# A change to a kernel

A Trainium2 kernel in raw Bass. Each change is traced through the code before it is run; then its result is given, and at the end why.

## The inputs

From the reference program:

~~~python
kernel_name = 'mk_xattn_ffn_d1_seqx_r4_b57ee9'
~~~

The reference program's inputs, by name, type and shape:

~~~text
x: float32 [32, 256, 256]
ctx_1024: float32 [32, 256, 256]
fside_Bx1xSxS2_0: float32 [32, 1, 256, 256]
L0_xattn_Wq: float32 [1024, 256]
L0_xattn_Wk: float32 [1024, 256]
L0_xattn_Wv: float32 [1024, 256]
L0_xattn_Wo: float32 [256, 1024]
L0_ffn_input_ids: int32 [2, 128]
L0_ffn_gate_w: float32 [16, 256]
L0_ffn_gate_b: float32 [16]
L0_ffn_w13: float32 [16, 256, 256]
L0_ffn_w2: float32 [16, 256, 128]
L0_ffn_w13_s: float32 [256, 256]
L0_ffn_w2_s: float32 [256, 128]
~~~

## The kernel

This version passes the check below. Parts that the changes do not touch are left out, as marked.

~~~python
from contextlib import ExitStack
import concourse.bass as bass
from concourse import mybir
F32 = mybir.dt.float32
F32R = mybir.dt.float32r
U32 = mybir.dt.uint32
I32 = mybir.dt.int32
BF16 = mybir.dt.bfloat16
ALU = mybir.AluOpType
ACT = mybir.ActivationFunctionType
AXX = mybir.AxisListType.X
P = 128
EPS = 1e-5
TOPK = 4
ROUTE_SCALE = 2.5
BIG = 3.0e38
DMA = 16
N_EXPERTS = 16
ATTENTION_WIDTH = 1024
# ... lines 20 to 26 stand in the diff
SET_BATCHES = 2
SET_TILES = SET_BATCHES * BATCH_TILES
SETS = GROUP_START[-1] // SET_BATCHES
GROUP_SETS = [n // SET_BATCHES for n in GROUP_BATCHES]
FIRST_SET = [start // SET_BATCHES for start in GROUP_START]
EARLY_SETS = SETS - 2
CLEAR_ROWS = 2 * P
def group_of(s):
    return sum(s >= start for start in FIRST_SET[1:GROUPS])
def units_filled(s):
    rows = (s - FIRST_SET[group_of(s)] + 1) * SET_BATCHES * BATCH_TOKENS * TOPK
    return ((rows + N_EXPERTS * (P - 1)) // P + 1) // 2
PAIRS_OF = [units_filled(FIRST_SET[g + 1] - 1) for g in range(GROUPS)]
TABLE_COLUMNS = [-(-2 * pairs // P) for pairs in PAIRS_OF]
ROUND_TO_TILE = float(P * 2 ** 23)
QUAD_TILES = 4
ROUND_DOWN_TILE = 1.5 * P * 2 ** 23
# ... lines 44 to 59 left out
    def tile(self, n):
        return self.tiles[n % self.size]
# ... lines 62 to 65 left out
def f32(ap):
    return ap.bitcast(F32)
# ... lines 68 to 71 left out
class Shared:
    def __init__(self, ctx, nc, B, S, D, n_exp):
# ... lines 74 to 82 left out
        self.slot = sb("slot", [P, B * S // P, TOPK], U32)
        self.weight = sb("weight", [P, B * S // P, TOPK])
# ... lines 85 to 90 left out
        self.s_xnout = [sem(f"s_xnout{i}") for i in range(2)]
        self.s_ident, self.s_gate = sem("s_ident"), sem("s_gate")
        wv_at = -(-nc.sbuf_base // 32) * 32
        self.wv = [sb("wv" + part, [P, D // P, ATTENTION_WIDTH], F32R) for part in ("_hi", "_lo")]
        at = -(-nc.sbuf_base // 32) * 32
        self.wqk = [sb(n, [P, D // P, ATTENTION_WIDTH], F32R) for n in ("wq_hi", "wq_lo", "wk_hi", "wk_lo")]
        self.s_weights = [sem(f"s_weights{i}") for i in range(N_EXPERTS)]
        block = 4 * TOPK * D
        self.blocks = [nc.alloc_sbuf_tensor_at(f"block{n}", [P, TOPK * D], F32, offset=at + n * block)[:, :]
                       for n in range(len(self.wqk) * D // P * ATTENTION_WIDTH // (TOPK * D))]
# ... lines 101 to 116 left out
        self.xn_rows = nc.dram_tensor("xn_rows", [EARLY, S, D], F32, kind="Internal").ap()
        self.router = Router(ctx, nc, self)
# ... lines 119 to 130 left out
    def clears_of(self, s):
        return units_filled(s) - (0 if s in FIRST_SET else units_filled(s - 1))
    def cleared_here(self, eng, s):
        eng.wait_ge(self.s_zero[s % 2], DMA * sum(self.clears_of(n) for n in range(s % 2, s + 1, 2)))
    def scattered_here(self, eng, b):
        g = sum(b >= start for start in GROUP_START[1:GROUPS])
        turns = (b - GROUP_START[g]) // 2 + 1
        eng.wait_ge(self.s_scat[g][b % 2], BATCH_TILES * TOPK * DMA * turns)
class Router:
    LEAD = N_EXPERTS // 2
    def __init__(self, ctx, nc, shared):
# ... lines 142 to 145 left out
        self.shared = shared
# ... lines 147 to 149 left out
        self.topf = sb("topf", [P, SET_TILES, TOPK])
        self.onehot = [sb(f"onehot{n}", [P, SET_TILES, TOPK, N_EXPERTS], BF16) for n in range(2)]
        self.mask = sb("mask", [P, SET_TILES + 1, N_EXPERTS], BF16)
        self.halves = sb("halves", [P, SET_TILES, 2, N_EXPERTS], BF16)
        self.prod = sb("prod", [P, SET_TILES, TOPK, N_EXPERTS])
        self.taken = sb("taken", [P, SET_TILES, TOPK])
# ... lines 156 to 163 left out
        self.found = sb("found", [P, SET_TILES, TOPK, N_EXPERTS])
        self.spot = [sb(f"spot{n}", [P, SET_TILES * TOPK]) for n in range(4)]
# ... lines 166 to 179 left out
    def choose(self, dve, s, k):
# ... lines 181 to 192 left out
        elif k in (3, 4):
# ... lines 194 to 196 left out
        elif k in (5, 6):
# ... lines 198 to 200 left out
        elif k == 7:
            self.chain.done(dve.tensor_copy(self.topf[:, :, :], self.topi[:, :, 0:TOPK]))
        elif k == 8:
            if s >= 2:
                dve.wait_ge(self.s_slot, s - 1)
            self.chain.done(dve.tensor_tensor(
                onehot, self.shared.iota[:, :].unsqueeze(1).unsqueeze(1).broadcast_to([P, SET_TILES, TOPK, N_EXPERTS]),
                self.topf[:, :, :].unsqueeze(3).broadcast_to([P, SET_TILES, TOPK, N_EXPERTS]), ALU.is_equal))
# ... lines 209 to 213 left out
        elif k == 11:
            self.chain.done(dve.tensor_tensor(self.prod[:, :, :, :], onehot,
                                              sc[:, :, :].unsqueeze(2).broadcast_to([P, SET_TILES, TOPK, N_EXPERTS]), ALU.mult))
# ... lines 217 to 222 left out
        else:
            dve.scalar_tensor_tensor(self.shared.weight[:, SET_TILES * s:SET_TILES * (s + 1), :], self.taken[:, :, :], ROUTE_SCALE,
                                     self.wrec[:, :].unsqueeze(2).broadcast_to([P, SET_TILES, TOPK]), ALU.mult,
# ... lines 226 to 243 left out
    PLACE_STEPS = 23
    def place(self, eng, chain, s, k):
        opens = s in FIRST_SET
# ... lines 247 to 256 left out
        if k == 0:
            if not opens:
                chain.done(eng.tensor_tensor(self.over[:, :], count, room, ALU.subtract))
        elif k == 1:
            chain.done(eng.tensor_scalar(self.over[:, :], count if opens else self.over[:, :], P / 2 - 0.5, ROUND_TO_TILE, ALU.add, ALU.add))
        elif k == 2:
            chain.done(eng.tensor_scalar(need, self.over[:, :], ROUND_TO_TILE, float(P) if opens else 0.0, ALU.subtract, ALU.max))
# ... lines 264 to 276 left out
        elif k == 8:
            chain.done(eng.tensor_tensor(fresh, ends, need if opens else self.used[:, :], ALU.subtract))
        elif k == 9:
            if not opens:
                chain.done(eng.tensor_tensor(gap, following, fresh, ALU.subtract))
                chain.done(eng.tensor_tensor(within, for_tiles(room), rank, ALU.subtract))
        elif k == 10:
            chain.done(eng.tensor_tensor(rank, rank, for_tiles(fresh), ALU.add))
            chain.done(eng.tensor_tensor(room, need if opens else self.used[:, :], count, ALU.subtract))
            if not opens:
                chain.done(eng.tensor_scalar(within, within, 0.0, 1.0, ALU.max, ALU.min))
                chain.done(eng.tensor_scalar(kept, need, 1.0, 1.0, ALU.min, ALU.subtract))
# ... lines 289 to 293 left out
        elif k == 12:
            if not opens:
                chain.done(eng.tensor_tensor(rank, rank, within, ALU.add))
                chain.done(eng.tensor_tensor(following, following, kept, ALU.subtract))
        elif k == 13:
            chain.done(eng.tensor_tensor(found[:, :, :, :], self.onehot[s % 2][:, :, :, :],
                                         rank.unsqueeze(2).broadcast_to([P, SET_TILES, TOPK, N_EXPERTS]), ALU.mult))
        elif k in (14, 15, 16):
            half = N_EXPERTS >> (k - 13)
            chain.done(eng.tensor_tensor(found[:, :, :, 0:half], found[:, :, :, 0:half], found[:, :, :, half:2 * half], ALU.add))
        elif k == 17:
            chain.done(eng.tensor_tensor(spot.rearrange("p (t j) -> p t j", j=TOPK), found[:, :, :, 0], found[:, :, :, 1], ALU.add))
# ... lines 306 to 309 left out
        elif k == 19:
            chain.done(eng.tensor_scalar(tile, tile, ROUND_DOWN_TILE, 1.0 / P - QUAD_TILES, ALU.subtract, ALU.mult))
            chain.done(eng.tensor_scalar(quad, quad, ROUND_DOWN_QUAD, 1.0 - 1.0 / P, ALU.subtract, ALU.mult))
# ... lines 313 to 319 left out
    def tabulate(self, dve, g):
        ends = self.ends[:, FIRST_SET[g]:FIRST_SET[g + 1], :].rearrange("p s e -> p (s e)")
# ... lines 322 to 324 left out
        dve.wait_ge(self.s_slot, FIRST_SET[g + 1])
        for q in range(TABLE_COLUMNS[g]):
# ... lines 327 to 333 left out
            self.chain.done(dve.tensor_scalar(back, turn, ROUND_DOWN_EXPERTS, -1.0, ALU.subtract, ALU.mult))
            self.chain.here(dve)
            at = sum(TABLE_COLUMNS[:g]) + q
            last = dve.tensor_scalar(self.shared.ended[:, at:at + 1], back, count, None, ALU.add)
            if q < TABLE_COLUMNS[g] - 1:
                self.chain.done(last)
        last.then_inc(self.s_ended, 1)
def attention_phase(nc, shared, *operands):
    shared.attention_operands = operands
def emit_attention(nc, shared, ident_dram, gate_wT, gate_b, iota, x, ctxT, mask, wqT, wkT, wvT, woT, x2, w13_sT, w2_sT, w13T, w2T):
    B, S, D = x.shape
    INNER = wqT.shape[1]
    DH = 64
    H = INNER // DH
    NT = S // P
    NK = D // P
    NP = H // 2
    NE = INNER // P
    G = B * H
# ... lines 353 to 363 stand in the diff
    RANK_STEP = 10
    RANKS_AT = [(SET_BATCHES * s + SET_BATCHES + 2) * H + RANK_STEP for s in range(EARLY_SETS)]
# ... lines 366 to 390 stand in the diff
    FIRST_CLEAR = 3
    with ExitStack() as ctx:
        def sb(name, shape, dt=F32):
            return ctx.enter_context(nc.sbuf_tensor(name, shape, dt))
        def sem(name):
            return ctx.enter_context(nc.semaphore(name))
        def pair_of(name, shape):
            return sb(name + "_hi", shape, F32R), sb(name + "_lo", shape, F32R)
        assert INNER == ATTENTION_WIDTH
        wq, wk = shared.wqk[0:2], shared.wqk[2:4]
        wv = shared.wv
        wo = pair_of("wo", [P, NE, D])
        CW = NT * S
        def slice_rows(w, k):
            return w[k * P:(k + 1) * P, :] if w is wqT else w.rearrange("(p k) n -> p k n", p=P)[:, k, :]
        chunks = [(slice_rows(w, k)[:, c:c + CW], [part[:, k, c:c + CW] for part in parts])
                  for c in range(0, INNER, CW) for w, parts in ((wkT, wk), (wqT, wq), (wvT, wv)) for k in range(NK)]
        EC = CW // D
        chunks += [(woT[c * P:(c + EC) * P, :].rearrange("(k p) n -> p k n", p=P), [part[:, c:c + EC, :] for part in wo])
# ... lines 410 to 420 left out
        c_in = Ring(sb, sem, "c_in", 2, [P, NK, S], F32)
# ... lines 422 to 426 left out
        cT = [pair_of(f"cT{i}", [P, NK, S]) for i in range(2)]
        V = sb("V", [P, NT, NP, 4, DH], F32R)
        att = pair_of("att", [P, NE, S])
        att_sum = [sb(f"att_sum{i}", [P, S]) for i in range(2)]
        K_HI, Q_HI, K_LO, Q_LO = range(4)
# ... lines 432 to 436 left out
        PT = [pair_of(f"PT{i}", [P, NT, S]) for i in range(PT_RING)]
        ways = shared.rows.tiles[:2] + x_in.tiles[2:0:-1] + E + [c_in.tiles[1], m_in.tiles[1]]
# ... lines 439 to 462 left out
        s_bn2, s_agg2, s_veps2, s_rstd2, s_xn2 = (sem(n) for n in ("s_bn2", "s_agg2", "s_veps2", "s_rstd2", "s_xn2"))
# ... lines 464 to 473 left out
        s_pj, s_hi, s_pjfree = sem("s_pj"), sem("s_hi"), sem("s_pjfree")
# ... lines 475 to 478 left out
        s_chi, s_clo = sem("s_chi"), sem("s_clo")
        uses, number = {}, {}
        def use(step, what):
            number[what] = len(number)
            uses.setdefault(step, []).append(what)
# ... lines 484 to 486 left out
        for g in range(G - H + WO_STEPS[-1] + 1):
            b, h = divmod(g, H)
            if g < G and g // 2 + QK_LEAD < G // 2:
                use(g, ("kq"[g % 2], g // 2 + QK_LEAD))
            for part, at in enumerate(WO_STEPS):
                n, late = divmod(g - at, H)
                if late == 0 and 0 <= n < B:
                    use(g, ("wo", n, part))
            if h == XT_STEP and b + 1 < B:
                use(g, ("xT", b + 1))
            if h == RT_STEP and 0 <= b - 2 < EARLY:
                use(g, ("rT", b - 2))
            ends = b - 2 == EARLY - 1
            if 0 <= b - 2 < EARLY and h == LG_STEP - (END_STEPS if ends else 0):
                use(g, ("lg", b - 2))
            if 0 <= b - 2 < EARLY and h == LT_STEP - (END_STEPS - 1 if ends else 0) and ((b - 2) % SET_BATCHES == SET_BATCHES - 1 or ends):
                use(g, ("lt", (b - 2) // SET_BATCHES))
            if g in RANKS_AT:
                use(g, ("rk", RANKS_AT.index(g)))
            for part, at in enumerate(V_STEPS):
                n, late = divmod(g - at, H)
                if late == 0 and n < B and (n or at >= 0):
                    use(g, ("v", n, part))
                if g == part and at < 0:
                    use(g, ("v", 0, part))
        steps = range(max(uses) + 1)
        def start_up(weight, part):
# ... lines 514 to 516 left out
            part(first[0])
            for i in range(K_HERE[0], Q_HERE[0]):
                weight(i)
            for what in first[1:]:
                part(what)
# ... lines 522 to 524 left out
        assert len(V_STEPS) == 2 * NT == len(WO_STEPS)
# ... lines 526 to 533 left out
        def _(sp):
            def load_x(n):
                if n < B:
                    if n >= x_in.size:
                        sp.wait_ge(s_x2out[n % x_in.size], DMA * (n // x_in.size))
                        sp.wait_ge(s_xn2, NT * (min(n - x_in.size, EARLY - 1) + 1))
                    sp.dma_start(x_in.tile(n)[:, :, :], x[n].rearrange("(p t) d -> p t d", p=P)).then_inc(x_in.sem(n), DMA)
            def load_context(n):
                if n < B:
                    if n >= c_in.size:
                        sp.wait_ge(s_clo, n - c_in.size + 1)
                    elif n:
                        sp.wait_ge(s_wlo, ways.index(c_in.tile(n)) + 1)
                    sp.dma_start(c_in.tile(n)[:, :, :], ctxT[n].rearrange("(p k) s -> p k s", p=P)).then_inc(c_in.sem(n), DMA)
            def load_mask(n):
                if n < B:
                    if n >= 2:
                        sp.wait_ge(s_max, H * (n - 1))
                    elif n:
                        sp.wait_ge(s_wlo, ways.index(m_in.tile(n)) + 1)
# ... lines 554 to 562 left out
            def stack(pair):
                src, to = qk_sp[qk_buf(pair)], qk_st[pair % 2]
                sp.wait_ge(s_pjfree, number[("q", pair)] + 1)
# ... lines 566 to 573 left out
            def store(b):
                sp.wait_ge(s_pjfree, number[("wo", b, WO_LAST)] + 1)
# ... lines 576 to 585 left out
            def store_normed(b):
                sp.wait_ge(s_xn2, NT * (b + 1))
                sp.dma_start(shared.xn_rows[b].rearrange("(p t) d -> p t d", p=P), xn2[b % 2][:, :, :]).then_inc(
                    shared.s_xnout[b % 2], DMA)
            def load_normed(b):
                sp.wait_ge(shared.s_xnout[b % 2], DMA * (b // 2 + 1))
# ... lines 592 to 604 left out
            sp.wait_ge(s_wlo, ways.index(x_in.tile(1)) + 1)
# ... lines 606 to 611 left out
            for g in steps:
                b, h = divmod(g, H)
# ... lines 614 to 623 left out
                if h == XN_OUT_STEP and 0 <= b - 2 < EARLY:
# ... lines 625 to 627 left out
                if g == SHARED_STEP - 6:
                    sp.wait_ge(s_clo, B)
                    for m, source in ((0, w13_sT.rearrange("(k p) n -> p k n", p=P)), (1, w2_sT)):
                        to = c_in.tiles[m][:, 0, :] if m else c_in.tiles[m][:, :, :]
                        sp.dma_start(to, source).then_inc(shared.s_sw, DMA)
                    sp.wait_ge(s_pj, number[("xT", B - 1)] + 1)
                    sp.dma_start(xn[:, :, :], shared.xn_rows[0].rearrange("(p t) d -> p t d", p=P)).then_inc(shared.s_first_rows, DMA)
                if g == WEIGHTS_STEP - 4:
                    sp.wait_ge(s_pj, number[("v", B - 1, 2 * NT - 1)] + 1)
                    for n in range(2):
                        shared.load_weights(sp, n, w13T, w2T)
                if 0 <= g - WEIGHTS_STEP < 4:
                    sp.wait_ge(s_pj, number[("q", B * NP - 1)] + 1)
                    for n in range(2 * (g - WEIGHTS_STEP) + 2, 2 * (g - WEIGHTS_STEP) + 4):
                        shared.load_weights(sp, n, w13T, w2T)
                if h == CM_STEP:
                    load_context(b + 1)
                    load_mask(b + 1)
                if h == WO_STEPS[-1] - H and b:
                    store(b - 1)
                    load_x(b + 2)
        @block.gpsimd
        def _(pool):
            pool.memset(mhalf[:, :], -0.5).then_inc(s_const, 1)
            pool.wait_ge(s_const, 1)
            for i in range(2):
                for a in range(2):
                    pool.memset(f32(qk_st[i][half(1 - a), a, K_LO, :]), 0.0).then_inc(s_qkz, 1)
            pool.wait_ge(s_qkz, 4)
            pool.memset(shared.ones[:, :], 1.0).then_inc(s_ones, 1)
            pool.wait_ge(s_ones, 1)
            pool.iota(rowcol[:, :], [[1, P]], base=0, channel_multiplier=-1,
                      allow_small_or_imprecise_dtypes=True).then_inc(s_iota, 1)
            pool.iota(shared.tile_at[:, :], [[P * P, max(TABLE_COLUMNS)]], base=0, channel_multiplier=P,
# ... lines 662 to 675 stand in the diff
                pool.tensor_tensor(att[1][:, j, :], att_sum[pair % 2][:, :], f32(att[0][:, j, :]), ALU.subtract).then_inc(s_attlo, 1)
            def inverse_std(b):
                pool.wait_ge(s_agg, b + 1)
                pool.tensor_scalar(veps[:, :], mv[:, :, 1], EPS, None, ALU.add).then_inc(s_veps, 1)
                pool.wait_ge(s_veps, b + 1)
                pool.tensor_tensor(rstd[:, :], veps[:, :], mhalf[:, :], ALU.pow).then_inc(s_rstd, 1)
            def inverse_std2(b):
                pool.wait_ge(s_agg2, b + 1)
# ... lines 684 to 695 stand in the diff
                g = sum(b >= start for start in GROUP_START[1:GROUPS])
                if t + j == 0:
                    if b % SET_BATCHES == 0:
                        pool.wait_ge(router.s_slot, b // SET_BATCHES + 1)
                        shared.cleared_here(pool, b // SET_BATCHES)
                    sv.wait(pool, b)
                pool.indirect_dma_start(
# ... lines 703 to 709 stand in the diff
                    i = wo_weight(g)
                    hi, lo = chunks[i][1]
                    pool.wait_ge(s_whi, i + 1)
                    pool.tensor_tensor(lo, staged(i), f32(hi), ALU.subtract).then_inc(s_olo, 1)
                n = g - SUM_LAG
                if n >= 0 and n % 2:
                    att_lo(n // 2)
                pool.wait_ge(s_exp, g + 1)
                pool.wait_ge(s_rinv, g + 1)
                e, r = E[g % E_RING], g % E_RING
# ... lines 720 to 733 stand in the diff
                    router.place(pool, router.placing, s, k)
                if g in scatter_at:
                    scatter(*scatter_at[g])
            for pair in range((G - SUM_LAG) // 2, G // 2):
                att_lo(pair)
        @block.tensor
        def _(pe):
            def bank(what):
                n = number[what]
                if n >= 2:
                    pe.wait_ge(s_pjfree, n - 1)
                return pj[n % 2]
            def fill(what):
                kind, n = what[0], what[1]
                ps = bank(what)
                if kind == "xT":
# ... lines 750 to 754 left out
                elif kind == "rT":
# ... lines 756 to 760 left out
                elif kind == "lg":
                    if n == 0:
                        pe.wait_ge(s_gatelo, 1)
                    pe.wait_ge(s_pjfree, number[("rT", n)] + 1)
                    for k in range(NK):
                        for part in range(2):
                            last = pe.matmul(ps[:, 0:S], gate[:, k, :, :].rearrange("p c n -> p (c n)"), xrT[part][:, k, :],
                                             start=k + part == 0, stop=k == NK - 1 and part == 1)
                elif kind == "lt":
                    pe.wait_ge(s_pjfree, number[("lg", min((n + 1) * SET_BATCHES, EARLY) - 1)] + 1)
                    last = pe.transpose(ps[:, 0:P], lgT[:, :], ident[:, :])
                elif kind == "rk":
                    last = router.ranks(pe, n, ps)
                elif kind == "v":
                    pe.wait_ge(s_clo, n + 1)
                    half_at, t = divmod(what[2], NT)
                    if n == 0 and t == 0:
                        pe.wait_ge(s_wlo, V_HERE[half_at])
                    for k in range(NK):
                        last = split_products(
                            pe, ps[:, :], [c[:, k, t * P:(t + 1) * P] for c in cT[n % 2]],
                            [w[:, k, half_at * 512:(half_at + 1) * 512] for w in wv], k == 0, k == NK - 1)
                elif kind == "q":
                    b, j = divmod(n, NP)
                    if b == 0 and j % (NP // 2) == 0:
                        pe.wait_ge(s_wlo, Q_HERE[2 * j // NP])
                    pe.wait_ge(s_pjfree, number[("xT", b)] + 1)
# ... lines 788 to 791 left out
                elif kind == "k":
                    b, j = divmod(n, NP)
                    if b == 0 and j % (NP // 2) == 0:
                        pe.wait_ge(s_wlo, K_HERE[2 * j // NP])
                    pe.wait_ge(s_clo, b + 1)
                    for k in range(NK):
                        last = split_products(
                            pe, ps[:, 0:S], [w[:, k, j * P:(j + 1) * P] for w in wk],
                            [c[:, k, :] for c in cT[b % 2]], k == 0, k == NK - 1)
                else:
                    if n == 0:
                        pe.wait_ge(s_olo, W_O - W_V)
                    half_at, t = divmod(what[2], NT)
# ... lines 805 to 809 left out
                last.then_inc(s_pj, 1)
            def scores(g):
                pair, a = divmod(g, 2)
# ... lines 813 to 816 left out
                for t in range(NT):
                    at = slice(t * P, (t + 1) * P)
                    pe.matmul(pS[g % 2][:, t, :], stacked[:, a, Q_HI, at], stacked[:, a, K_HI, :], start=True, stop=False)
                    last = pe.matmul(pS[g % 2][:, t, :], plain[:, Q_HI, at], stacked[:, a, K_LO, :], start=False, stop=True)
# ... lines 821 to 830 left out
            def values(g):
                pair, a = divmod(g, 2)
                b, j = divmod(pair, NP)
                pe.wait_ge(s_ptlo, g + 1)
                if a == 0 and j % (NP // 2) == 0:
                    pe.wait_ge(s_pjfree, number[("v", b, NT - 1 if j == 0 else 2 * NT - 1)] + 1)
                if g >= 2:
                    pe.wait_ge(s_sum, g - 1)
                for k in range(NT):
                    for part in range(2):
                        last = pe.matmul(pV[g % 2][:, 0:S], V[:, k, j, 2 * a:2 * a + 2, :],
                                         PT[g % PT_RING][part][:, k, :], start=k + part == 0, stop=k == NT - 1 and part == 1)
# ... lines 843 to 846 left out
            for g in steps:
                if 0 <= g < G:
# ... lines 849 to 852 left out
                if 0 <= g - T_LAG < G:
# ... lines 854 to 856 left out
                if 0 <= g - PV_LAG < G:
# ... lines 858 to 861 left out
        def _(act):
# ... lines 863 to 865 left out
            def hi_part(what):
# ... lines 867 to 869 left out
                act.wait_ge(s_pj, number[what] + 1)
                ps = pj[number[what] % 2]
                if kind == "xT":
                    if n >= 2:
                        act.wait_ge(s_pj, number[("q", (n - 1) * NP - 1)] + 1)
                    last = act.activation(xnT[n % 2][0][:, :, :], ps[:, :].rearrange("p (k s) -> p k s", k=NK), ACT.Copy)
                elif kind == "rT":
                    if n:
                        act.wait_ge(s_pj, number[("lg", n - 1)] + 1)
                    last = act.activation(xrT[0][:, :, :], ps[:, :].rearrange("p (k s) -> p k s", k=NK), ACT.Copy)
                elif kind == "v":
                    half_at, t = divmod(what[2], NT)
                    if n and t == 0:
                        act.wait_ge(s_PV, (n - 1) * H + (half_at + 1) * H // 2)
# ... lines 884 to 892 left out
            for g in steps:
# ... lines 894 to 898 left out
                if 0 <= n < G:
# ... lines 900 to 908 left out
                if 0 <= n < G:
                    pair, a = divmod(n, 2)
# ... lines 911 to 918 left out
                if 0 <= m < G:
# ... lines 920 to 925 left out
                if 0 <= n < G and n % 2:
                    pair = n // 2
                    b, j = divmod(pair, NP)
                    act.wait_ge(s_sum, n + 1)
                    if b and j % (NP // 2) == 0:
                        act.wait_ge(s_pj, number[("wo", b - 1, NT - 1 if j == 0 else WO_LAST)] + 1)
                    act.activation(att[0][:, j, :], att_sum[pair % 2][:, :], ACT.Copy).then_inc(s_atthi, 1)
                if g == H:
# ... lines 934 to 936 left out
                if g == SHARED_STEP:
                    act.wait_ge(s_pj, number[("v", B - 1, 2 * NT - 1)] + 1)
                    act.wait_ge(shared.s_sw, 2 * DMA)
                    act.activation(shared.sw13[0][:, :, 0:2 * EXPERT_WIDTH], c_in.tiles[0][:, :, :], ACT.Copy)
                    act.activation(shared.sw13[0][:, :, 2 * EXPERT_WIDTH:], shared.gate[:, :, :], ACT.Copy)
                    act.activation(shared.sw2[0], c_in.tiles[1][:, 0, :], ACT.Copy).then_inc(shared.s_swhi, 1)
                if g in SET_FROM:
                    t = SET_FROM.index(g)
                    act.wait_ge(s_pjfree, number[("lt", t)] + 1)
                    router.exponentials(act, t)
            act.activation(shared.warm[:, :], shared.gate_b[:, 0:1], ACT.Silu)
        @block.vector
        def _(dve):
# ... lines 950 to 959 left out
            def apply_norm(b, t):
                if t == 0:
                    dve.wait_ge(s_rstd, b + 1)
                    if b:
                        dve.wait_ge(s_pj, number[("xT", b - 1)] + 1)
                dve.tensor_scalar(xn[:, t, :], x_in.tile(b)[:, t, :], mv[:, t, 0:1], rstd[:, t:t + 1],
                                  ALU.subtract, ALU.mult).then_inc(s_xn, 1)
            def statistics2(b, t):
                dve.wait_ge(s_pjfree, number[("wo", b, NT + t)] + 1)
# ... lines 969 to 976 left out
            def lo_part(what):
                kind, n = what[0], what[1]
                ps = pj[number[what] % 2]
                if kind == "lg":
                    dve.wait_ge(s_pj, number[what] + 1)
                    turn, at = divmod(n, SET_BATCHES)
                    if at == 0 and turn:
                        dve.wait_ge(s_pj, number[("lt", turn - 1)] + 1)
                    for t in range(NT):
                        mine = slice((at * NT + t) * 2 * N_EXPERTS, (at * NT + t + 1) * 2 * N_EXPERTS)
# ... lines 987 to 989 left out
                if kind == "lt":
                    dve.wait_ge(s_pj, number[what] + 1)
                    tiles = min(SET_BATCHES, EARLY - n * SET_BATCHES) * NT
                    dve.reduce_sum(router.sc[n % 2][:, 0:tiles, :],
                                   ps[:, 0:tiles * 2 * N_EXPERTS].rearrange("p (t i e) -> p t e i", t=tiles, i=2), AXX).then_inc(s_pjfree, 1)
                    return
                if kind == "rk":
                    dve.wait_ge(s_pj, number[what] + 1)
                    router.keep_ranks(dve, n, ps).then_inc(s_pjfree, 1)
                    return
                if kind == "wo":
                    dve.wait_ge(s_pj, number[what] + 1)
                    half_at, t = divmod(what[2], NT)
                    if half_at:
                        dve.wait_ge(s_pjfree, number[("wo", n, t)] + 1)
# ... lines 1005 to 1010 left out
                if kind == "rT":
                    hi, lo = xrT
                    last = dve.tensor_tensor(lo[:, :, :], ps[:, :].rearrange("p (k s) -> p k s", k=NK), f32(hi[:, :, :]), ALU.subtract)
                elif kind == "xT":
                    hi, lo = xnT[n % 2]
                    last = dve.tensor_tensor(lo[:, :, :], ps[:, :].rearrange("p (k s) -> p k s", k=NK), f32(hi[:, :, :]), ALU.subtract)
                elif kind == "v":
                    half_at, t = divmod(what[2], NT)
                    j = half_at * NP // 2
                    hi, lo = (V[:, t, j:j + NP // 2, at, :] for at in (slice(0, 4, 3), slice(1, 3)))
                    last = dve.tensor_tensor(lo, ps[:, :].rearrange("p (j a d) -> p j a d", a=2, d=DH), f32(hi), ALU.subtract)
                else:
                    plain = qk_sp[qk_buf(n)]
                    hi, lo = (K_HI, K_LO) if kind == "k" else (Q_HI, Q_LO)
                    last = dve.tensor_tensor(plain[:, lo, :], ps[:, 0:S], f32(plain[:, hi, :]), ALU.subtract)
# ... lines 1026 to 1032 left out
            def weight_lo(i):
                hi, lo = chunks[i][1]
                dve.wait_ge(s_whi, i + 1)
                dve.tensor_tensor(lo, staged(i), f32(hi), ALU.subtract).then_inc(s_wlo, 1)
# ... lines 1037 to 1042 left out
            for g in steps:
                b, h = divmod(g, H)
                if 0 <= g < G:
                    r = g % E_RING
                    dve.wait_ge(s_S, g + 1)
                    if g < E_RING:
                        dve.wait_ge(s_wlo, ways.index(E[g]) + 1)
# ... lines 1050 to 1058 left out
                if 0 <= g - EXP_LAG < G:
                    inverse_sums(g - EXP_LAG)
                n = g - SUM_LAG
                if 0 <= n < G:
                    pair, a = divmod(n, 2)
# ... lines 1064 to 1069 left out
                if 0 <= g - T_LAG < G:
                    n = g - T_LAG
                    dve.wait_ge(s_pthi, n + 1)
                    hi, lo = PT[n % PT_RING]
                    dve.tensor_tensor(lo[:, :, :], pT[n % 2][:, :, :], f32(hi[:, :, :]), ALU.subtract).then_inc(s_ptlo, 1)
# ... lines 1075 to 1078 left out
                if 0 <= g < G and b + 1 < B:
                    if h in BN_STEPS:
                        statistics(b + 1, BN_STEPS.index(h))
                    if h == AG_STEP:
                        aggregate(b + 1)
                    if h in XN_STEPS:
                        apply_norm(b + 1, XN_STEPS.index(h))
                if 0 <= b - 1 < EARLY:
                    if h in BN2_STEPS:
                        statistics2(b - 1, BN2_STEPS.index(h))
                    if h == AG2_STEP:
                        aggregate2(b - 1)
                if g == H:
                    dve.wait_ge(s_gatehi, 1)
                    for k in range(NK):
                        last = dve.tensor_tensor(gate[:, k, :, N_EXPERTS:2 * N_EXPERTS],
                                                 shared.gate[:, k, :].unsqueeze(1).broadcast_to([P, COPIES, N_EXPERTS]),
                                                 f32(gate[:, k, :, 0:N_EXPERTS]), ALU.subtract)
# ... lines 1097 to 1099 left out
                if g == SHARED_STEP + 1:
                    dve.wait_ge(shared.s_swhi, 1)
                    for at, source in ((slice(0, 2 * EXPERT_WIDTH), c_in.tiles[0]), (slice(2 * EXPERT_WIDTH, None), shared.gate)):
                        dve.tensor_tensor(shared.sw13[1][:, :, at], source[:, :, :], f32(shared.sw13[0][:, :, at]), ALU.subtract)
                    dve.tensor_tensor(shared.sw2[1], c_in.tiles[1][:, 0, :], f32(shared.sw2[0]), ALU.subtract).then_inc(shared.s_swlo, 1)
                for t in range(SETS - 1):
                    for k in CHOICE_AT.get(g - choice_start(t), ()):
                        router.choose(dve, t, k)
                if g == TABLE_AT:
                    router.tabulate(dve, 0)
def count_of(kind, units):
    return sum(u[0] == kind for u in units)
def expert_phase(nc, shared, x2, comb_dram, w13T, w2T, w13_sT, w2_sT, out):
    emit_attention(nc, shared, *shared.attention_operands, w13_sT, w2_sT, w13T, w2T)
    B, S, D = x2.shape
    N_EXP = w13T.shape[0]
    INTER = w2T.shape[1]
    NT, NK = S // P, D // P
    H1 = 2 * INTER
    LAST = B - 1
    router = shared.router
    assert B == GROUP_START[-1] and N_EXP == N_EXPERTS and S == BATCH_TOKENS and EARLY == LAST
# ... lines 1122 to 1127 left out
    waiting = [b for b in range(B) if b not in PARKED]
    for g in range(GROUPS):
        for k in range(PAIRS_OF[g]):
            units.append(("sorted", g, k))
            while len(waiting) > ENDING and first_c[g] + k + 1 >= sorted_before(waiting[0] // SET_BATCHES) + 4 * (waiting[0] % SET_BATCHES) + 2:
                units.append(("dense", waiting.pop(0)))
# ... lines 1134 to 1143 left out
    LATE_RANKS = {SETS - 2: 0, SETS - 1: CHOOSE_AT + 9}
    LATE_PLACES = 4
    LATE_STEPS = -(-router.PLACE_STEPS // LATE_PLACES)
    TABLE_AT = LATE_RANKS[SETS - 1] + LATE_STEPS + 1
    scattered = shared.scattered_before
    BATCH_STEPS, SCATTER_FROM = 4, 10
    scatter_at, fetch_at, at = {}, {}, SCATTER_FROM
    for b in range(scattered, B):
        if b // SET_BATCHES in LATE_RANKS:
            at = max(at, LATE_RANKS[b // SET_BATCHES] + LATE_STEPS + 2)
# ... lines 1154 to 1170 left out
    for n, step in enumerate(gather_of):
# ... lines 1172 to 1213 left out
    with ExitStack() as ctx:
# ... lines 1215 to 1249 left out
        NXT, NGA = len(xT), len(gate_act)
        hT = [pair_of(f"ehT{n}", [P, NT, P]) for n in range(2)] + [shared.hidden_third]
        NHT = len(hT)
# ... lines 1253 to 1319 left out
        def _(sp):
# ... lines 1321 to 1327 left out
            def load_dense(b):
# ... lines 1329 to 1331 left out
                if m in (2, 3):
                    kept = EARLY - 1 - (EARLY - 1 - m) % 2
                    sp.wait_ge(shared.s_xnout[m % 2], DMA * (kept // 2 + 1))
                sp.wait_ge(shared.s_xnout[b % 2], DMA * (b // 2 + 1))
# ... lines 1336 to 1374 left out
            def load_to_scatter(b):
# ... lines 1376 to 1378 left out
                sp.wait_ge(shared.s_xnout[b % 2], DMA * (b // 2 + 1))
                sp.dma_start(to_scatter[n % 2][:, :, :], rows_of(shared.xn_rows[b])).then_inc(s_toscat[n % 2], DMA)
            def spread_experts(g):
                sp.wait_ge(router.s_ended, g + 1)
                for q in range(TABLE_COLUMNS[g]):
                    n, at = min(P, 2 * PAIRS_OF[g] - q * P), 2 * first_c[g] + q * P
                    column = sum(TABLE_COLUMNS[:g]) + q
                    sp.dma_start(expert_of[0:1, at:at + n], shared.ended[0:n, column:column + 1]).then_inc(s_et[g], DMA)
# ... lines 1387 to 1409 left out
        def _(pool):
# ... lines 1411 to 1415 left out
            def split_second(e):
# ... lines 1417 to 1419 left out
                pool.tensor_tensor(split2(e, 1), shared.raw_weights(e)[1], f32(split2(e, 0)), ALU.subtract).then_inc(s_w2lo, 1)
# ... lines 1421 to 1423 left out
            def scatter(b, t, j):
                g = sum(b >= start for start in GROUP_START[1:GROUPS])
                n = b - scattered
                if t + j == 0:
                    if b % SET_BATCHES == 0:
                        pool.wait_ge(router.s_slot, b // SET_BATCHES + 1)
# ... lines 1430 to 1466 left out
        def _(pe):
# ... lines 1468 to 1555 left out
            for i in STEPS:
# ... lines 1557 to 1564 left out
                for s, at in LATE_RANKS.items():
                    if i == at:
                        router.ranks(pe, s, pR).then_inc(s_rank, 1)
        @block.scalar
        def _(act):
# ... lines 1570 to 1586 left out
            def keep_logits(i):
                w = worked(i)
                act.wait_ge(s_GU, w + 1)
                act.activation(router.sc[SET % 2][:, NT:2 * NT, :], pR[:, 0:NT * N_EXP].rearrange("p (t e) -> p t e", t=NT), ACT.Copy).then_inc(s_lg, 1)
# ... lines 1591 to 1631 left out
        def _(dve):
# ... lines 1633 to 1637 left out
            def weight_lo(e):
                dve.wait_ge(s_whi, e + 1)
                dve.tensor_tensor(split13(e, 1), shared.raw_weights(e)[0], f32(split13(e, 0)), ALU.subtract).then_inc(s_w13lo, 1)
# ... lines 1641 to 1652 left out
            def x_lo(i):
# ... lines 1654 to 1657 left out
                hi, lo = xT[w % NXT]
                dve.tensor_tensor(lo[:, :, :], pT[w % 2][:, :, :], f32(hi[:, :, :]), ALU.subtract).then_inc(s_xlo, 1)
# ... lines 1660 to 1663 left out
            def hidden_lo(i):
                w = worked(i)
                dve.wait_ge(s_hhi, w + 1)
                hi, lo = hT[w % NHT]
                dve.tensor_tensor(lo[:, :, :], hidden_source(i), f32(hi[:, :, :]),
                                  ALU.subtract).then_inc(s_hlo, 1)
# ... lines 1670 to 1677 left out
            def combine(n, part):
# ... lines 1679 to 1689 left out
                dve.wait_ge(s_cg[n % NCB], TOPK * DMA * (n // NCB + 1))
                if joins[b] and at_dense[b] + 5 <= gather_of[n] + COMBINE:
                    dve.wait_ge(s_yde, turn_of[b] + 1)
                if t == 0:
                    acc_here(dve, use)
                    dve.wait_ge(router.s_weight, b // SET_BATCHES + 1)
# ... lines 1696 to 1702 left out
            for i in STEPS:
# ... lines 1704 to 1727 left out
                for turn, (s, at) in enumerate(LATE_RANKS.items()):
                    if i == at:
                        dve.wait_ge(s_rank, turn + 1)
                        router.keep_ranks(dve, s, pR).then_inc(s_placed, 1)
                        dve.wait_ge(s_placed, turn + 1)
                        dve.wait_ge(router.s_slot, s)
# ... lines 1734 to 1740 left out
def program(nc, ins, out):
    B, S, D = ins["x"].shape
    n_exp = ins["gate_wT"].shape[1]
    x2 = nc.dram_tensor("x_plus_attention", [B, S, D], F32, kind="Internal").ap()
    comb = nc.dram_tensor("combination_weights", [B, n_exp, S], F32, kind="Internal").ap()
    with ExitStack() as ctx:
        shared = Shared(ctx, nc, B, S, D, n_exp)
# ... lines 1748 to 1750 left out
def kernel(**inputs):
# ... lines 1752 to 1769 left out
    ins = {n: nc.dram_tensor(f"in_{n}", a.shape, mybir.dt.from_np(a.dtype), kind="ExternalInput").ap()
# ... lines 1771 to 1775 left out
~~~

## The check

Each version is built for the chip and then run in the instruction-level simulator with its race detector on. The run must end, and the outputs must be finite and agree with the reference within bounds. A version can fail by a data race, a semaphore race, a deadlock, NaN or inf, wrong values, a read of memory that it has not written, or a refusal by the build. The simulator fills memory that was never written with NaN and refuses most reads of bytes that still belong to an earlier tile.

## Change 1, to the kernel above

~~~diff
--- before.py
+++ after.py
@@ -20,7 +20,7 @@
 EXPERT_WIDTH = 128
 BATCH_TOKENS = 256
 BATCH_TILES = BATCH_TOKENS // P
-GROUP_BATCHES = (26, 6)
+GROUP_BATCHES = (24, 8)
 GROUPS = len(GROUP_BATCHES)
 GROUP_START = [sum(GROUP_BATCHES[:g]) for g in range(GROUPS + 1)]
 EARLY = GROUP_START[-1] - 1
@@ -353,11 +353,11 @@
     EXP_LAG, T_LAG, PV_LAG, SUM_LAG = 1, 3, 4, 5
     E_RING, PT_RING, QK_RING = 5, 3, 3
     QK_LEAD = QK_RING - 1
-    CM_STEP, CS_STEP = 1, 3
+    CM_STEP, CS_STEPS = 1, (2, 6)
     BN_STEPS, AG_STEP, XN_STEPS, XT_STEP = (0, 2), 4, (6, 8), 9
     V_STEPS = (12 - H, 13 - H, 4, 5)
-    WO_STEPS = (14, H, H + 6, H + 8)
-    BN2_STEPS, AG2_STEP, XN2_STEP, XN_OUT_STEP, RT_STEP, LG_STEP, LT_STEP = (10, 11), 12, 13, 0, 2, 7, 8
+    WO_STEPS = (15, H + 1, H + 7, H + 8)
+    BN2_STEPS, AG2_STEP, XN2_STEPS, XN_OUT_STEP, RT_STEP, LG_STEP, LT_STEP = (10, 11), 12, (14, H), 0, 2, 4, 8
     END_STEPS = 2
     router = shared.router
     SET_FROM = [(SET_BATCHES * s + SET_BATCHES + 1) * H + LT_STEP + 1 for s in range(SETS - 1)]
@@ -366,25 +366,26 @@
     CHOICE_AT = {10: (0,), 11: (1,), 13: (2, 3), 14: (4,), 15: (5, 6), 17: (7, 8), 19: (11,), 21: (9,), 22: (10,), 23: (12, 13), 24: (14, 15)}
     def choice_start(s):
         return (SET_BATCHES * s + SET_BATCHES + 1) * H
-    PLACES = 2
+    PLACES, PLACE_STEPS = 2, (1, 3, 5, 7, 8, 9, 10, 11, 13, 15)
     place_at = {}
     for s in range(EARLY_SETS):
+        at = [g for g in range(RANKS_AT[s] + 1, RANKS_AT[s] + 2 * H) if g % H in PLACE_STEPS]
         for k in range(router.PLACE_STEPS):
-            place_at.setdefault(RANKS_AT[s] + 1 + k // PLACES, []).append((s, k))
-    SCATTER_STEPS = 1.9
-    scatter_at, step = {}, 0.0
+            place_at.setdefault(at[k // PLACES], []).append((s, k))
+    placed_by = [max(g for g, ks in place_at.items() if (s, router.PLACE_STEPS - 1) in ks) for s in range(EARLY_SETS)]
+    scatter_at, step = {}, 1
     for b in range(EARLY_SETS * SET_BATCHES):
-        step = max(step, RANKS_AT[b // SET_BATCHES] + 2 + (router.PLACE_STEPS - 1) // PLACES)
-        if step + SCATTER_STEPS * BATCH_TILES * TOPK >= G:
+        step = max(step, placed_by[b // SET_BATCHES] + 2) | 1
+        if step + 2 * BATCH_TILES * TOPK > G + 1:
             break
         for n in range(BATCH_TILES * TOPK):
-            scatter_at[int(step)] = (b, n // TOPK, n % TOPK)
-            step += SCATTER_STEPS
+            scatter_at[step] = (b, n // TOPK, n % TOPK)
+            step += 2
     scattered = 1 + max(b for b, t, j in scatter_at.values())
     reload_at = {step - 8: b for step, (b, t, j) in scatter_at.items() if t + j == 0}
     shared.scattered_before = scattered
     assert len(scatter_at) == scattered * BATCH_TILES * TOPK and len(reload_at) == scattered and max(scatter_at) < G
-    TABLE_AT = RANKS_AT[FIRST_SET[1] - 1] + 4 + (router.PLACE_STEPS - 1) // PLACES
+    TABLE_AT = placed_by[FIRST_SET[1] - 1] + 3
     SHARED_STEP = G - H + V_STEPS[-1] + 3
     WEIGHTS_STEP = G - 4
     clear_after = [(s, n) for s in range(SETS) for n in range(units_filled(s) - shared.clears_of(s), units_filled(s))]
@@ -662,14 +663,16 @@
                       allow_small_or_imprecise_dtypes=True).then_inc(s_iota, 1)
             router.clear_leads(pool)
             pool.wait_ge(router.s_lead, router.LEADS)
-            def split_context(b):
+            def split_context(b, part):
+                hi, lo = cT[b % 2]
+                if part:
+                    pool.wait_ge(s_chi, b + 1)
+                    pool.tensor_tensor(lo[:, :, :], c_in.tile(b)[:, :, :], f32(hi[:, :, :]), ALU.subtract).then_inc(s_clo, 1)
+                    return
                 if b >= 2:
                     pool.wait_ge(s_pj, max(number[("k", b * NP - NP - 1)], number[("v", b - 2, 2 * NT - 1)]) + 1)
                 c_in.wait(pool, b)
-                hi, lo = cT[b % 2]
                 pool.tensor_copy(hi[:, :, :], c_in.tile(b)[:, :, :]).then_inc(s_chi, 1)
-                pool.wait_ge(s_chi, b + 1)
-                pool.tensor_tensor(lo[:, :, :], c_in.tile(b)[:, :, :], f32(hi[:, :, :]), ALU.subtract).then_inc(s_clo, 1)
             def att_lo(pair):
                 pool.wait_ge(s_atthi, pair + 1)
                 j = pair % NP
@@ -684,12 +687,13 @@
                 pool.tensor_scalar(veps2[:, :], mv2[:, :, 1], EPS, None, ALU.add).then_inc(s_veps2, 1)
                 pool.wait_ge(s_veps2, b + 1)
                 pool.tensor_tensor(rstd2[:, :], veps2[:, :], mhalf[:, :], ALU.pow).then_inc(s_rstd2, 1)
-            def apply_norm2(b):
-                pool.wait_ge(s_rstd2, b + 1)
-                if b >= 2:
-                    pool.wait_ge(shared.s_xnout[b % 2], DMA * (b // 2))
-                    pool.wait_ge(s_pj, number[("rT", b - 2)] + 1)
-                for t in range(NT):
+            def apply_norm2(b, t):
+                if t == 0:
+                    pool.wait_ge(s_rstd2, b + 1)
+                    if b >= 2:
+                        pool.wait_ge(shared.s_xnout[b % 2], DMA * (b // 2))
+                        pool.wait_ge(s_pj, number[("rT", b - 2)] + 1)
+                if t < NT:
                     pool.tensor_scalar(xn2[b % 2][:, t, :], x_in.tile(b)[:, t, :], mv2[:, t, 0:1], rstd2[:, t:t + 1],
                                        ALU.subtract, ALU.mult).then_inc(s_xn2, 1)
             def scatter(b, t, j):
@@ -703,7 +707,8 @@
                     out=shared.sorted_rows[g], out_offset=bass.IndirectOffsetOnAxis(ap=shared.slot[:, b * NT + t, j:j + 1], axis=0),
                     in_=sv.tile(b)[:, t, :], in_offset=None).then_inc(shared.s_scat[g][b % 2], DMA)
             inverse_std(0)
-            split_context(0)
+            for part in range(2):
+                split_context(0, part)
             for g in range(G):
                 b, h = divmod(g, H)
                 if wo_weight(g) is not None:
@@ -720,14 +725,18 @@
                 for t in range(NT):
                     last = pool.tensor_scalar(e[:, t, :], e[:, t, :], rinv[:, r, t:t + 1], 1.0, ALU.mult, ALU.mult)
                 last.then_inc(s_norm, 1)
-                if h == CS_STEP and b + 1 < B:
-                    split_context(b + 1)
+                if h in CS_STEPS and b + 1 < B:
+                    split_context(b + 1, CS_STEPS.index(h))
                 if h == AG_STEP and b + 1 < B:
                     inverse_std(b + 1)
                 if h == AG2_STEP and 0 <= b - 1 < EARLY:
                     inverse_std2(b - 1)
-                if h == XN2_STEP and 0 <= b - 1 < EARLY:
-                    apply_norm2(b - 1)
+                for t, at in enumerate(XN2_STEPS):
+                    n, late = divmod(g - at, H)
+                    if late == 0 and 0 <= n - 1 < EARLY:
+                        apply_norm2(n - 1, t)
+                    elif g == G - 1 and late + 1 == H and n + 1 == EARLY:
+                        apply_norm2(EARLY - 1, t)
                 for s, k in place_at.get(g, ()):
                     if k == 0:
                         pool.wait_ge(s_pjfree, number[("rk", s)] + 1)
~~~

### Trace

1. Hunks in order.
 - `GROUP_BATCHES` goes from (26, 6) to (24, 8). It feeds `FIRST_SET`, `units_filled`, `PAIRS_OF`, `s_scat`, `s_zero` and the tables.
 - `CS_STEPS`, `WO_STEPS`, `XN2_STEPS` and `LG_STEP` move fills of `pj` and Pool work.
 - `place_at`, `scatter_at`, `reload_at` and `TABLE_AT` are rebuilt.
 - `split_context` is split into a hi and a lo part (`cT`, `s_chi`, `s_clo`).
 - `apply_norm2` is split by tile (`xn2`, `s_xn2`).
 - The start call and the Pool loop dispatch follow these.

2. Group sizes. `SETS` = 16, `EARLY_SETS` = 14, `EARLY` = 31, and `FIRST_SET` becomes [0, 12, 16].
 - Group 0 has 24576 rows: (24576 + 2032)//128 = 207, and (207 + 1)//2 = 104 pairs. Group 1 has 8192 rows: 79, then 40 pairs.
 - The old numbers are 112 and 32, so the total stays 144. `TABLE_COLUMNS` stays [2, 1], since 208 needs two columns and 80 needs one.
 - `spread_experts` copies 128 and 80 entries, then 80. No table grows.

3. Does the new opening set 12 get its clears? `clears_of(12)` is `units_filled(12)` = (4080//128 + 1)//2 = 16. The wait on `s_zero[0]` asks for 16 + 5·8 + 16 = 72 clears, all in `clear_after`. That list is built from the same functions and still has 144 entries. The issuing lines are left out; through set 12, 120 clears are needed against 112 before, and its scatter starts at step 479.

4. Place steps. `RANKS_AT[0]` = 74, so the first twelve allowed steps are 75, 77, 79, 81, 83, 85, 87, 88, 89, 90, 91, 93. There are 23 micro-steps in pairs, so index 11 is needed, and it is 93.
 - For s = 13, `RANKS_AT` = 490: 491, 493, 495, 497 and so on, with index 11 at 509, below G = 512.
 - `placed_by[s]` is therefore 93 + 32s. The next ranks come at 106 + 32s, so successive sets do not overlap.
 - `choose` step 8 for s runs at 65 + 32s and waits `s_slot >= s - 1`. That place ended at 29 + 32s, which is earlier. `onehot[s % 2]` is protected.

5. Scatter steps. The first step is 95, and eight scatters two apart give 16 steps per batch. Set 1 asks for 127, exactly where batch 1 ended, so batch b starts at 95 + 16b.
 - b = 25 runs 495 to 509, and 495 + 16 = 511 is not above 513. b = 26 starts at 511 and 527 > 513 breaks. `scattered` = 26 and the asserts hold.
 - The old rule, at 15.2 steps per batch, also stopped at 26. Now batches 24 and 25 belong to group 1.
 - `scattered_here(25)` gives turns (25 − 24)//2 + 1 = 1, one batch of 8 DMAs on `s_scat[1][1]`. Batch 27 gives 2 turns on the same semaphore. The parity start at 24 is even, so counts match.

6. Reloads. They come at 87 + 16b. `store_normed(b)` is at 16(b + 2), long before. The `sv` slot of b − 2 had its last scatter at 77 + 16b, ten steps before. The old margin was about nine. The ring size and its wait are left out.

7. `TABLE_AT` = 445 + 3 = 448. VectorE waits `s_slot >= 12`, given by Pool at step 445. Pool at 445 needs `s_rinv` from the VectorE step 446, already issued, so no cycle.
 - Suspicion: does tabulation now cut into a choice? 448 − 48 = 400 = 12·32 + 16, so it sits between steps (5, 6) and (7, 8) of set 12. The old step, 473, sat at offset 9, before a choice began.
 - Live then are `topi` and `sc`. `topf`, `onehot`, `prod`, `taken` are written only from offset 17 on. The scratch of `tabulate` is in left-out lines; both run on one chain. No printed line overwrites a live value.

8. Context split. Hi runs at h = 2 and lo at h = 6.
 - The hi part keeps the wait for the last `k` and `v` of b − 2 and `c_in.wait`. The lo part waits `s_chi >= b + 1`.
 - Readers `k` and `v` of batch b + 1 first appear at h = 12 and wait `s_clo`. SP reloads the slot only after `s_clo`. The load is issued at SP step h = 1, before Pool needs it at h = 2. Closed by `pe.wait_ge(s_clo, b + 1)`.

9. Norm split, index check. t = 0 runs at 16n + 14 and t = 1 at 16n + 16, for batch n − 1.
 - First: batch 0 at steps 30 and 32. Last: batch 30 has t = 0 at 510, and t = 1 would be 512, outside the loop.
 - At g = 511 with at = 16, divmod(495, 16) = (30, 15), so late + 1 = 16 and n + 1 = 31 = `EARLY`: `apply_norm2(30, 1)` runs. With at = 14, late is 1 and nothing happens. Each batch gives two increments.

10. Are inputs still alive for the delayed t = 1? `aggregate2(n)` rewrites `mv2` at 16(n + 1) + 12, and Pool rewrites `rstd2` after it; t = 1 was at 16(n + 1). The guard of `mv2` is in left-out lines. The `xn2` tile is protected by the t = 0 waits on `s_xnout` and `rT`, which precede t = 1 on Pool.

11. Does SP block on the late increment? At step 16b, `store_normed(b - 2)` waits for 2(b − 1), reached at Pool step 16b. That needs scores of 16b and, through VectorE, 16b + 1, both pair 8b, whose q fill was at 16b − 3. Its stack precedes, as far as the schedule shows. `rT` at 16b + 2 then follows.
 - `load_x(b + 2)` at 16b + 8 would wait for batch b − 1 if `x_in` had three tiles, reached only at Pool step 16b + 16. But three tiles would have made the old code wait at SP step 24 for Pool step 29, while pair 14's stack, needed by scores 28, follows its q at step 25. With four tiles the wait is for batch b − 2, reached at 16b. The size is left out, yet only the larger ring fits.

12. Fills of `pj`. Normally `rT` is at h = 2 and `lg` at h = 4, with `lg` waiting `s_pjfree` of `rT`. For batch 30, `lg` moves to 4 − 2 = 2, the same step 514 as `rT`.
 - `use` lists `rT` first, so its number is lower. PE waits there for both evacuations. They depend on values of 509, in PE step 513. The fill calls' place in the step is left out; before or after `values` there is no cycle. `lt` at 519 follows.

13. `wo` parts move to 15, 17, 23, 24. `att[0]` pair 0 of the next batch is written at h = 6 behind part 1 at h = 1; pair 4 at h = 14 behind part 3 at h = 8. The second-half pairs finish on Pool at h = 4, before part 2 at h = 7. `statistics2` at h = 10 waits `s_pjfree` of `wo`. The loop bound stays 521.

14. Expert phase. `LATE_RANKS` still covers 14 and 15, and scattering resumes at batch 26 with set 13 already placed. Group 1 units start after 104 sorted pairs instead of 112. A buffer reuse that relied on group 0 holding every early scatter would now miss 24 and 25, but no such line is printed.

15. Weighing: no printed line breaks. The riskiest new access is the delayed `xn2` tile, closed by `sp.wait_ge(s_xn2, NT * (b + 1))`. Residual risk lies in the step-514 fills and in expert-phase reuse after group 1's early scatters. The forecast is a pass.

Verdict before the run: it passes the check (chance of passing: 70 in 100).

### Result

The version passed the check. It also gave the right result on a Trainium2 chip.

## Why change 1 passed

A near version deadlocked:

~~~text
DeadlockException: Deadlock detected!
simulate(): machine quiescent with 17 timeline(s) still parked — deadlock:
  Core 0: SP is stuck at I-2483 (DMACopy, kernel.py:589): s_xn2 (Sem165) is 61 and must be >= 62. Everything found on this core that adds to it has run; PL I-7085 (TensorScalarPtr, kernel.py:697) is the last in program order.
  Core 0: PE is stuck at I-24325 (Matmult, kernel.py:766): s_xn2 (Sem165) is 61 and must be >= 62. Everything found on this core that adds to it has run; PL I-7085 (TensorScalarPtr, kernel.py:697) is the last in program order.
  Core 0: DVE is s
~~~

From that version to this one:

~~~diff
--- before.py
+++ after.py
@@ -736,4 +736,6 @@
                     if late == 0 and 0 <= n - 1 < EARLY:
                         apply_norm2(n - 1, t)
+                    elif g == G - 1 and late + 1 == H and n + 1 == EARLY:
+                        apply_norm2(EARLY - 1, t)
                 for s, k in place_at.get(g, ()):
                     if k == 0:
~~~

The easiest place to break was the last batch of the split norm. Tile 1 of `apply_norm2` moved to `XN2_STEPS` entry `H`, so batch m gets it at step 16m + 32. For m = 30 that is step 512, outside Pool's `for g in range(G)` with G = 512. The replaced kernel did both tiles in one call at `XN2_STEP` 13, step 509 for batch 30, so nothing fell outside.

The line that keeps it right is `elif g == G - 1 and late + 1 == H and n + 1 == EARLY`. At g = 511 with at = 16, divmod(495, 16) is (30, 15), so it calls `apply_norm2(EARLY - 1, t)` with t = 1, after tile 0 at 510.

The near version differs only by that branch. Thirty full batches and one tile give 30·2 + 1 = 61. The message shows `s_xn2` at 61 with 62 demanded and every increment run. SP is stuck at I-2483, which likely is the wait in `store_normed(30)`, NT·31 = 62; PE waits for the same value.

The deciding rule comes from the code and the message: a wait for NT increments per batch needs every one issued, inside the loop or after it.

The trace in hindsight. The forecast was right. Step 9 decided it: it ran the loop to 512, evaluated the `elif` at 511 and counted two increments per batch. A figure in step 6 is false. Step 6 says "The old margin was about nine"; by the old 1.9-step rule, batch 0's last scatter was at step 100 and batch 2's reload at 111, so it was eleven. The new ten is thus one step tighter.

Steps 3, 6, 7, 10, 11, 12 and 14 touched left-out lines; step 11's four-tile ring was inferred, not read. The pass settles, for these inputs, the doubts about the step-514 fills, the tabulation scratch and the reuse after batches 24 and 25.

To carry over. When per-batch work is split and a part is pushed past the batch's own steps, run the last batch against the loop bound and count its increments against the final wait.
